# A change to a kernel

A Trainium2 kernel in raw Bass. Each change is traced through the code before it is run; then its result is given, and at the end why.

## The inputs

The reference program's inputs, by name, type and shape:

~~~text
x: float32 [100000, 64]
src: int32 [50000]
dst: int32 [50000]
edge_type_8: int32 [50000]
node_type_4: int32 [100000]
L0_gnn_k_lin: float32 [4, 64, 64]
L0_gnn_q_lin: float32 [4, 64, 64]
L0_gnn_v_lin: float32 [4, 64, 64]
L0_gnn_a_lin: float32 [4, 64, 64]
L0_gnn_rel_att: float32 [8, 64, 64]
L0_gnn_rel_msg: float32 [8, 64, 64]
L0_gnn_rel_pri: float32 [8]
L0_gnn_skip: float32 [4]
L1_gnn_proj_cosim: float32 [64, 64]
L1_gnn_W_ffn: float32 [64, 64]
L1_gnn_b_ffn: float32 [64]
L2_gnn_W0: float32 [64, 128]
L2_gnn_b0: float32 [128]
L2_gnn_W1: float32 [128, 64]
L2_gnn_b1: float32 [64]
L3_gnn_Wq: float32 [64, 64]
L3_gnn_bq: float32 [64]
L3_gnn_Wk: float32 [64, 64]
L3_gnn_bk: float32 [64]
L3_gnn_Wv: float32 [64, 64]
L3_gnn_bv: float32 [64]
L3_gnn_Wo: float32 [64, 64]
L3_gnn_bo: float32 [64]
L3_gnn_Wf: float32 [64, 64]
L3_gnn_bf: float32 [64]
L3_gnn_gamma: float32 [64]
L3_gnn_beta: float32 [64]
~~~

## The kernel

This version passes the check below. Parts that the changes do not touch are left out, as marked.

~~~python
from contextlib import ExitStack
import numpy as np
import concourse.bass as bass
from concourse import mybir
P = 128
D = 64
NODES = 100000
EDGES = 50000
GE = 512
TU = GE // P
U = 3
AHEAD = 6
NG = -(-EDGES // GE)
EP = NG * GE
# ... lines 15 to 19 left out
TW = 68
# ... lines 21 to 52 left out
    def back(self, lag):
        return Step(self.n - lag, self.k + (self.s - lag) // self.u, (self.s - lag) % self.u, self.u)
    def on(self):
        return not isinstance(self.n, int) or 0 <= self.n < NG
# ... lines 57 to 63 left out
def wait(eng, sem, value, passed=None):
    if isinstance(value, int) and value <= 0:
        return
    eng.wait_ge(sem, value)
    if passed is not None and not isinstance(value, int):
        eng.sem_inc(passed, 1)
class Chain:
    def __init__(self, eng, sem, step, per):
        self.eng, self.sem, self.base, self.per, self.i = eng, sem, step.n * per, per, 0
    def link(self, ins):
        self.i += 1
        assert self.i <= self.per
        ins.then_inc(self.sem, 1)
        self.eng.wait_ge(self.sem, self.base + self.i)
    def put(self, ins):
        self.i += 1
        assert self.i <= self.per
        ins.then_inc(self.sem, 1)
    def join(self):
        self.eng.wait_ge(self.sem, self.base + self.i)
    def end(self):
        assert self.i == self.per, (self.i, self.per)
class Norm:
    def __init__(self, sb, sem, name, rows):
        self.rows = rows
        self.sum = sb(f"{name}_sum", [P, rows], F32)
        self.cent = sb(f"{name}_cent", [P, rows, D], F32)
        self.sq = sb(f"{name}_sq", [P, rows, D], F32)
        self.ss = sb(f"{name}_ss", [P, rows], F32)
        self.std = sb(f"{name}_std", [P, rows], F32)
        self.rstd = sb(f"{name}_rstd", [P, rows], F32)
        self.centered = sem(f"{name}_centered")
        self.squared = sem(f"{name}_squared")
        self.summed = sem(f"{name}_summed")
        self.rooted = sem(f"{name}_rooted")
        self.chain = sem(f"{name}_chain")
    def over(self, small):
        return small[:, :].unsqueeze(2).broadcast_to([P, self.rows, D])
    def total(self, v, x):
        return v.tensor_reduce(self.sum[:, :], x, AX, ALU.add)
    def shift(self, v, x):
        v.scalar_tensor_tensor(out=self.cent[:, :, :], in0=self.over(self.sum), scalar=-1.0 / D, in1=x,
                               op0=ALU.mult, op1=ALU.add).then_inc(self.centered, 1)
# ... lines 107 to 109 left out
    def square(self, a, st):
        a.wait_ge(self.centered, st.n + 1)
        wait(a, self.summed, st.n)
        a.activation(self.sq[:, :, :], self.cent[:, :, :], ACT.Square).then_inc(self.squared, 1)
# ... lines 114 to 119 left out
    def sumsq(self, v, st):
        v.wait_ge(self.squared, st.n + 1)
        v.tensor_reduce(self.ss[:, :], self.sq[:, :, :], AX, ALU.add).then_inc(self.summed, 1)
    def root(self, a, st, eps):
        a.wait_ge(self.summed, st.n + 1)
        a.activation(self.std[:, :], self.ss[:, :], ACT.Sqrt, bias=eps, scale=1.0 / D).then_inc(self.rooted, 1)
    def recip(self, v, c, st):
        v.wait_ge(self.rooted, st.n + 1)
        c.link(v.reciprocal(self.rstd[:, :], self.std[:, :]))
    def relu_to(self, v, out):
        return v.scalar_tensor_tensor(out=out, in0=self.cent[:, :, :], scalar=0.0, in1=self.over(self.rstd),
                                      op0=ALU.max, op1=ALU.mult)
class Small:
    def __init__(self, s, name, rows=RN):
        self.rows = rows
        self.sum, self.ss, self.std, self.rstd = [s.sb(f"{name}_{n}", [P, rows]) for n in ("sum", "ss", "std", "rstd")]
        self.sq = s.sb(f"{name}_sq", [P, rows, D])
        self.squared, self.summed, self.rooted, self.inverted = [
            s.sem(f"{name}_{n}") for n in ("squared", "summed", "rooted", "inverted")]
    def over(self, small):
        return small[:, :].unsqueeze(2).broadcast_to([P, self.rows, D])
    def square(self, a, cent, st):
        wait(a, self.summed, st.n)
        a.activation(self.sq[:, :, :], cent, ACT.Square).then_inc(self.squared, 1)
    def sumsq(self, v, st):
        v.wait_ge(self.squared, st.n + 1)
        wait(v, self.rooted, st.n)
        v.tensor_reduce(self.ss[:, :], self.sq[:, :, :], AX, ALU.add).then_inc(self.summed, 1)
    def root(self, a, st, eps):
        a.wait_ge(self.summed, st.n + 1)
        wait(a, self.inverted, st.n)
        a.activation(self.std[:, :], self.ss[:, :], ACT.Sqrt, bias=eps, scale=1.0 / D).then_inc(self.rooted, 1)
    def recip(self, v, st):
        v.wait_ge(self.rooted, st.n + 1)
        v.reciprocal(self.rstd[:, :], self.std[:, :]).then_inc(self.inverted, 1)
class Scope:
# ... lines 156 to 162 left out
    def sb(self, name, shape, dt=F32):
        return self.ctx.enter_context(self.nc.sbuf_tensor(f"{self.tag}_{name}", shape, dt))
    def ps(self, name, shape, dt=F32):
        return self.ctx.enter_context(self.nc.psum_tensor(f"{self.tag}_ps_{name}", shape, dt))
# ... lines 167 to 173 left out
def edge_rows(table, at, width=D):
    return table[bass.ds(at, GE), :].rearrange("(u p) f -> p u f", p=P)
# ... lines 176 to 189 left out
    e.VT = dram("vt", [D, EP])
    e.U1 = dram("u1", [2 * EP, D])
# ... lines 192 to 205 left out
        e.pe_passed, e.sp_passed, e.pool_passed = [keep.sem(f"{n}_passed") for n in ("pe", "sp", "pool")]
        e.cst = keep.sb("consts", [P, CONST_W])
        e.wts = keep.sb("weights", [P, WEIGHT_W])
        e.C = {n: e.cst[:, a:b] for n, (a, b) in CONST_AT.items()}
        e.W = {n: e.wts[:, a:b] for n, (a, b) in WEIGHT_AT.items()}
# ... lines 211 to 224 left out
        e.ptrs = keep.sb("ptrs", [P, CH, 2])
# ... lines 226 to 241 left out
def tables(nc, e, dst_row, chunk_id, edge_id, src_idx, dst_idx, node_type, consts, weights):
    UT = 9
    NB = -(-CH // P)
    with ExitStack() as ctx:
# ... lines 246 to 268 left out
        loaded, chain, turned, carried, stored, back = [s.sem(n) for n in
# ... lines 270 to 272 left out
        x_in, copied, typed, row_out = s.sems("x_in", UT), s.sem("copied"), s.sem("typed"), s.sems("row_out", UT)
        types_in, cleared = s.sem("types_in"), s.sem("cleared")
        with nc.Block() as block:
# ... lines 276 to 306 left out
            def _(act):
                act.wait_ge(weights_in, 16)
                act.activation(sig[0:D, :], e.W["skip"][0:D, :], ACT.Sigmoid).then_inc(sig_e, 1)
                def body(st):
                    if st.on():
                        act.wait_ge(copied, st.n + 1)
                        act.wait_ge(typed, st.n + 1)
# ... lines 314 to 318 left out
            def _(v):
# ... lines 320 to 322 left out
                def link(ins):
                    n[0] += 1
                    ins.then_inc(chain, 1)
                    v.wait_ge(chain, n[0])
# ... lines 327 to 333 left out
                v.wait_ge(turned, 1)
# ... lines 335 to 347 left out
                att = e.W["att"].rearrange("p (c m) -> p c m", c=4)
                pri = e.W["pri"].unsqueeze(2).broadcast_to([P, 4, D])
                link(v.tensor_tensor(att, att, pri, ALU.mult))
                link(v.tensor_scalar(e.W["att"], e.W["att"], 1.0 / 8.0, None, ALU.mult))
# ... lines 352 to 377 left out
                        link(v.scalar_tensor_tensor(out=total[:, :], in0=wide[:, :], scalar=e.C["ident"][:, third:third + 1],
                                                    in1=total[:, :], op0=ALU.mult, op1=ALU.add))
# ... lines 380 to 385 left out
                def body(st):
                    if st.on():
# ... lines 388 to 390 left out
                        v.tensor_copy(row[st.s][:, :, D], types[:, bass.ds(st.n * RN, RN)]).then_inc(typed, 1)
# ... lines 392 to 406 left out
            def _(pe):
                wait(pe, loaded, 80, e.pe_passed)
                wait(pe, local_done, 1, e.pe_passed)
                pe.transpose(pt[0:1, :], start[:, CH - 1:CH], e.C["ident"]).then_inc(turned, 1)
                wait(pe, row_done, 1, e.pe_passed)
                pe.matmul(pc[:, :], rows[0:1, 0:P], e.C["ones"][0:1, 0:1], start=True, stop=True).then_inc(carried, 1)
# ... lines 413 to 418 left out
class Dense:
# ... lines 420 to 428 left out
        self.hx, self.f1 = one("hx"), one("f1")
        self.h2t, self.h3t = s.sb("dh2t", [P, GE]), s.sb("dh3t", [P, GE])
        self.hid = s.sb("dhid", [P, 2, GE])
# ... lines 432 to 443 left out
    def on(self, b):
        return 0 <= b.n < self.count
# ... lines 446 to 449 left out
    def sync(self, sp, st):
        if self.on(st):
            wait(sp, self.x2_done, st.n - (U - 1), self.e.sp_passed)
            sp.dma_start(self.xin[st.s][:, :, :], node_rows(self.e.x, self.at(st))).then_inc(self.x_in[st.s], 16)
        b = st.back(2)
        if self.on(b):
            wait(sp, self.h2_done, b.n + 1, self.e.sp_passed)
            sp.dma_start(node_rows(self.e.U2, self.at(b) + EP), self.h2[b.s][:, :, :]).then_inc(self.h2_out[b.s], 16)
        b = st.back(4)
        if self.on(b):
            wait(sp, self.h3_done, b.n + 1, self.e.sp_passed)
            wait(sp, self.h3_rows, b.n + 1, self.e.sp_passed)
            sp.dma_start(node_rows(self.e.U3, self.at(b) + EP), self.h3[b.s][:, :, :]).then_inc(self.h3_out[b.s], 16)
        b = st.back(6)
        if self.on(b):
            wait(sp, self.x4_done, b.n + 1, self.e.sp_passed)
            sp.dma_start(node_rows(self.e.out, self.at(b)), self.x4[b.s][:, :, :]).then_inc(self.x4_out[b.s], 16)
    def sync_end(self, sp):
        for sems in (self.h2_out, self.h3_out, self.x4_out):
            for i in range(U):
                wait(sp, sems[i], 16 * len(range(i, self.count, U)), self.e.sp_passed)
    def vector(self, v, st, part):
        e, d, d1, f, f1, g = self.e, st, st.back(1), st.back(2), st.back(3), st.back(4)
        n2, n3, n4 = self.n2, self.n3, self.n4
        if part == 0:
# ... lines 475 to 488 left out
            if self.on(d):
                v.wait_ge(self.x2_done, d.n + 1)
                wait(v, self.c2_done, d.n)
                v.tensor_reduce(n2.sum[:, :], self.x2[d.s][:, :, :], AX, ALU.add).then_inc(self.total2, 1)
            if self.on(g):
                n4.sumsq(v, g)
        if part == 1:
# ... lines 496 to 501 left out
            if self.on(f):
# ... lines 503 to 505 left out
                wait(v, self.hx_done, f.n - (U - 1))
                v.tensor_tensor(self.x3[f.s][:, :, :], self.ps_m[:, :, 0, :], self.x2[f.s][:, :, :], ALU.add).then_inc(self.x3_done, 1)
            if self.on(g):
                wait(v, self.x4_done, g.n)
                v.tensor_tensor(self.hx[:, :, :], self.ps_h[:, :, 1, :], self.x3[g.s][:, :, :], ALU.add).then_inc(self.hx_done, 1)
        if part == 2:
# ... lines 512 to 515 left out
            if self.on(g):
                v.wait_ge(n4.inverted, g.n + 1)
                v.tensor_tensor(self.f1[:, :, :], self.ps_h[:, :, 0, :], n4.over(n4.rstd), ALU.mult).then_inc(self.f1_done, 1)
            if self.on(f):
                n3.sumsq(v, f)
        if part == 3:
            if self.on(g):
# ... lines 523 to 525 left out
                v.wait_ge(self.hx_done, g.n + 1)
                wait(v, self.x4_out[g.s], 16 * g.k)
                v.tensor_tensor(self.x4[g.s][:, :, :], self.f1[:, :, :], self.hx[:, :, :], ALU.add).then_inc(self.x4_done, 1)
    def scalar(self, a, st, part):
        e, d, f, g, d1, f1 = self.e, st, st.back(2), st.back(4), st.back(1), st.back(3)
        eps = e.C["eps"]
        def scale_rows(n, cent, h, b, out, done, rows):
            a.wait_ge(n.inverted, b.n + 1)
            wait(a, out[b.s], 16 * b.k)
            for j in range(rows):
                m = a.activation(h[b.s][:, j, :], cent[:, j, :], ACT.Relu, scale=n.rstd[:, j:j + 1])
            m.then_inc(done, 1)
        if part == 0:
            if self.on(d1):
                scale_rows(self.n2, self.c2[d1.s], self.h2, d1, self.h2_out, self.h2_done, RN)
            if self.on(g):
                a.wait_ge(self.h_ready, g.n + 1)
                self.n4.square(a, self.ps_h[:, :, 0, :], g)
            if self.on(f1):
                scale_rows(self.n3, self.c3[f1.n % 2], self.h3, f1, self.h3_out, self.h3_done, RN - self.ON_V)
        if part == 1:
            if self.on(d1):
                a.wait_ge(self.t2, d1.n + 1)
                a.copy(self.h2t[:, :], self.ps_t2[:, :]).then_inc(self.t2_kept, 1)
            if self.on(g):
                self.n4.root(a, g, eps)
            if self.on(d):
                a.wait_ge(self.c2_done, d.n + 1)
                self.n2.square(a, self.c2[d.s][:, :, :], d)
        if part == 2:
            if self.on(f1):
                a.wait_ge(self.t3, f1.n + 1)
                a.copy(self.h3t[:, :], self.ps_t3[:, :]).then_inc(self.t3_kept, 1)
            if self.on(f):
                a.wait_ge(self.c3_done, f.n + 1)
                self.n3.square(a, self.c3[f.n % 2][:, :, :], f)
            if self.on(d1):
                for half in range(2):
                    a.wait_ge(self.hid_ready, 2 * d1.n + half + 1)
                    a.activation(self.hid[:, half, :], self.ps_hid[half][:, :], ACT.Relu, bias=e.W["b0"]).then_inc(self.hid_kept, 1)
        if part == 3:
            if self.on(d):
                self.n2.root(a, d, eps)
            if self.on(f):
                self.n3.root(a, f, eps)
    def tensor(self, pe, st, part):
        e, m2, d, f = self.e, st.back(2), st.back(1), st.back(3)
        passed = e.pe_passed
        def turn(ps, rows):
            for c in range(4):
                m = pe.transpose(ps[:, c * P:(c + 1) * P], rows[:, 2 * c:2 * c + 2, :].rearrange("p a f -> p (a f)"),
                                 e.C["ident"])
            return m
        if part == 0:
            if self.on(m2):
# ... lines 581 to 583 left out
                for j in range(RN):
                    a, c = j % 2, j // 2
                    if j % 4 == 0:
                        pe.matmul(self.ps_m[:, j:j + 4, :, :], e.ones3[:, :], e.bias_m[:, :, :, :], start=True, stop=False,
                                  skip_group_check=True)
                    m = pe.matmul(self.ps_m[:, j, :, :], self.hid[:, a, c * P:(c + 1) * P], e.w1_pair[:, :, :],
                                  start=False, stop=(j % 4 == 3), skip_group_check=True)
# ... lines 591 to 601 left out
        if part == 2:
            if self.on(d):
                wait(pe, self.t2_kept, d.n + 1, passed)
                for half in range(2):
                    wait(pe, self.hid_kept, 2 * (d.n - 1) + half + 1, passed)
                    pe.matmul(self.ps_hid[half][:, :], e.W["w0"][64 * half:64 * half + 64, :],
                              self.h2t[64 * half:64 * half + 64, :], start=True, stop=True).then_inc(self.hid_ready, 1)
        if part == 3:
            if self.on(f):
                wait(pe, self.t3_kept, f.n + 1, passed)
                wait(pe, self.hx_done, f.n, passed)
                wait(pe, self.f1_done, f.n, passed)
                for bank in range(2):
                    pe.matmul(self.ps_h[:, 4 * bank:4 * bank + 4, :, :], e.ones3[:, :], e.bias_h[:, :, :, :],
                              start=True, stop=False, skip_group_check=True)
                    for c in (2 * bank, 2 * bank + 1):
                        m = pe.matmul(self.ps_h[:, 2 * c:2 * c + 2, :, :], self.h3t[:, c * P:(c + 1) * P],
                                      e.W["wf2"], start=False, stop=(c % 2 == 1), skip_group_check=True)
# ... lines 620 to 622 left out
def dense(nc, e, count):
    with ExitStack() as ctx:
# ... lines 625 to 629 left out
        xd = [s.sb(f"xd{i}", [P, TU, TW]) for i in range(XU)]
# ... lines 631 to 635 left out
        with nc.Block() as block:
            @block.gpsimd
            def _(pool):
                pairs = e.T0.rearrange("n (a b) -> (n a) b", b=2)
                PACE = 6
                for c in range(CH):
                    if c % PACE == 0:
                        wait(pool, den.x2_done, c // PACE, e.pool_passed)
                    if c % PACE == PACE // 2:
                        wait(pool, den.f1_done, c // PACE - 4)
                    pool.indirect_dma_start(pairs, bass.IndirectOffsetOnAxis(ap=e.scat_ptr[:, c:c + 1], axis=0),
                                            e.ptr_pay[:, c, :], None, bounds_check=NP * TW // 2 - 1,
                                            oob_is_err=False).then_inc(ptr_out, 16)
                wait(pool, ptr_out, 16 * CH, e.pool_passed)
                first = -(-CH // PACE)
                for k, b in enumerate(early):
                    i = k % XU
                    wait(pool, xd_out[i], 16 * (k // XU), e.pool_passed)
                    for u in range(TU):
# ... lines 655 to 660 left out
                        pool.indirect_dma_start(xd[i][:, u, :], None, e.T0,
                                                bass.IndirectOffsetOnAxis(ap=e.gather0[:, b, TU + u:TU + u + 1], axis=0),
                                                bounds_check=NP - 1, oob_is_err=False).then_inc(gathered[i], 16)
            @block.sync
            def _(sp):
                for n in range(count + 6):
                    den.sync(sp, den.step(n))
                    for k in stored_at(n):
                        i = k % XU
                        wait(sp, gathered[i], 16 * TU * (k // XU + 1), e.sp_passed)
                        sp.dma_start(edge_rows(e.XD, early[k] * GE, TW), xd[i][:, :, :]).then_inc(xd_out[i], 16)
                den.sync_end(sp)
                for i in range(XU):
                    wait(sp, xd_out[i], 16 * len(range(i, len(early), XU)), e.sp_passed)
            @block.vector
            def _(v):
                for n in range(den.steps()):
                    for part in range(den.PARTS):
                        den.vector(v, den.step(n), part)
            @block.scalar
            def _(a):
                for n in range(den.steps()):
                    for part in range(den.PARTS):
                        den.scalar(a, den.step(n), part)
            @block.tensor
            def _(pe):
                for n in range(den.steps()):
                    for part in range(den.PARTS):
                        den.tensor(pe, den.step(n), part)
def scores(nc, e):
    with ExitStack() as ctx:
        s = Scope(nc, ctx, "sc")
# ... lines 693 to 719 stand in the diff
        with nc.Block() as block:
            @block.gpsimd
            def _(pool):
# ... lines 723 to 729 stand in the diff
                                                bass.IndirectOffsetOnAxis(ap=e.gather0[:, b.n, u:u + 1], axis=0),
                                                bounds_check=NP - 1, oob_is_err=False).then_inc(gathered[i], 16)
                    if b.n in LATE:
                        wait(pool, type_kept, b.n - (U - 1), e.pool_passed)
                        wait(pool, xd_out[i], 16 * (late_of(b.n) - 1), e.pool_passed)
                        for u in range(TU):
                            pool.indirect_dma_start(xg[i][:, TU + u, :], None, e.T0,
                                                    bass.IndirectOffsetOnAxis(ap=e.gather0[:, b.n, TU + u:TU + u + 1], axis=0),
                                                    bounds_check=NP - 1, oob_is_err=False).then_inc(dst_in[i], 16)
                run_groups(pool, body, U, 0)
            @block.sync
            def _(sp):
                def body(st):
                    if st.on():
# ... lines 744 to 750 stand in the diff
                    b = st.back(1)
# ... lines 752 to 764 stand in the diff
                    wait(sp, rows_kept, 2 * b + 2, e.sp_passed)
                    for to, rows in ((e.logit, lrows), (e.dtype_row, trows)):
                        sp.dma_start(to[b * P * P:(b * P + n) * P].rearrange("(r p) -> r p", p=P), rows[0:n, b, :]).then_inc(l_out, 16)
                wait(sp, l_out, 32 * NB, e.sp_passed)
                for sems in (h_out, v_out):
                    for i in range(U):
                        wait(sp, sems[i], 16 * len(range(i, NG, U)), e.sp_passed)
                for i in range(U):
                    wait(sp, xd_out[i], 16 * len([b for b in LATE if b % U == i]), e.sp_passed)
            @block.vector
# ... lines 775 to 781 stand in the diff
                    if st.on():
                        v.wait_ge(gathered[st.s], 16 * TU * (st.k + 1))
                        if st.n in LATE:
                            v.wait_ge(dst_in[st.s], 16 * TU * late_of(st.n))
                        else:
                            v.wait_ge(xd_in[st.s], 16 * early_of(st.n))
                        c.put(nrm.total(v, xg[st.s][:, :, 0:D]))
                    if b.on():
                        v.wait_ge(q_ready, b.n + 1)
                        v.wait_ge(et_in[b.s], 16 * (b.k + 1))
                        wait(v, r_ready, b.n)
# ... lines 793 to 825 stand in the diff
            def _(a):
                def body(st):
# ... lines 828 to 846 stand in the diff
                        for u in range(TU):
# ... lines 848 to 855 stand in the diff
                    n = min(P, CH - b * P)
                    a.copy(lrows[0:n, b, :], ps_t[0:n, b, 0:P]).then_inc(rows_kept, 1)
                    a.copy(trows[0:n, b, :], ps_t[0:n, b, P:2 * P]).then_inc(rows_kept, 1)
            @block.tensor
            def _(pe):
# ... lines 861 to 899 stand in the diff
                for b in range(NB):
                    n = min(P, CH - b * P)
                    pe.transpose(ps_t[0:n, b, 0:P], lmajor[:, b * P:b * P + n], e.C["ident"])
                    m = pe.transpose(ps_t[0:n, b, P:2 * P], tmajor[:, b * P:b * P + n], e.C["ident"])
                m.then_inc(l_turned, 1)
def softmax(nc, e):
    with ExitStack() as ctx:
        s = Scope(nc, ctx, "sm")
        lg, a1, a2, a3, a4, m = [s.sb(n, [P, CH]) for n in ("lg", "a1", "a2", "a3", "a4", "m")]
        ones = s.sb("ones", [P, CH])
        ends = s.sb("ends", [1, 2, P])
        srcs = s.sb("srcs", [P, NG, TU])
        carried = s.sb("carried", [1, P + 1])
        carry = s.sb("carry", [P, 1])
        eid = s.sb("eid", [P, CH], I32)
        eidf = s.sb("eidf", [P, CH])
        ps_a, ps_b, ps_c = s.ps("a", [1, P]), s.ps("b", [1, P]), s.ps("c", [P, 1])
        loaded, stored, chain, p_ready, iot = s.sem("loaded"), s.sem("stored"), s.sem("chain"), s.sem("pr"), s.sem("iot")
        local, turned, row_done, back, alpha_done = [s.sem(n) for n in ("local", "turned", "row", "back", "alpha")]
        max_done = s.sem("maxd")
        with nc.Block() as block:
            @block.sync
            def _(sp):
                sp.dma_start(lg[:, :], e.logit.rearrange("(p j) -> p j", j=CH)).then_inc(loaded, 16)
                wait(sp, alpha_done, 1, e.sp_passed)
                sp.dma_start(e.alpha.rearrange("(p j) -> p j", j=CH), a1[:, :]).then_inc(stored, 16)
                wait(sp, stored, 16, e.sp_passed)
# ... lines 927 to 934 left out
            def _(pe):
                for i in range(4):
# ... lines 937 to 940 left out
                    pe.transpose(ps_a[:, :], val[:, col:col + 1], e.C["ident"])
                    pe.transpose(ps_b[:, :], pre[:, col:col + 1], e.C["ident"]).then_inc(turned, 1)
                    wait(pe, row_done, i + 1, e.pe_passed)
                    row = carried[0:1, 0:P] if i % 2 == 0 else carried[0:1, 1:P + 1]
                    pe.matmul(ps_c[:, :], row, e.C["ones"][0:1, 0:1], start=True, stop=True).then_inc(back, 1)
            @block.vector
            def _(v):
                n = [0]
                def link(ins):
                    n[0] += 1
                    ins.then_inc(chain, 1)
                    v.wait_ge(chain, n[0])
                def seg_scan(i, val, pre, x, is_max):
                    rev = slice(None, None, -1 if i % 2 else 1)
# ... lines 955 to 961 left out
                    v.wait_ge(turned, i + 1)
# ... lines 963 to 994 left out
                link(v.reciprocal(a1[:, :], a1[:, :]))
# ... lines 996 to 998 left out
                last, frst = e.ptrs[:, :, 0], e.ptrs[:, :, 1]
# ... lines 1000 to 1006 left out
                choose(e.idx1, last, eidf[:, :], EP)
                choose(e.idxsd, frst, eidf[:, :], 0)
                link(v.tensor_copy(srcs[:, :, :], e.gather0[:, :, 0:TU]))
                choose(e.idx2, last, srcs[:, :, :].rearrange("p a b -> p (a b)"), EP)
def attend(nc, e):
    with ExitStack() as ctx:
# ... lines 1013 to 1016 left out
        xd = slots("xd", [P, TU, TW])
# ... lines 1018 to 1021 left out
        hx = slots("hx", [P, TU, 2 * D])
        xh = slots("xh", [P, GE])
        ps_m = [s.ps(f"m{i}", [P, GE]) for i in range(U)]
        ps_y = [s.ps(f"y{i}", [P, TU, D]) for i in range(2)]
        ps_t = s.ps("t", [P, GE])
        nrm = s.norm("n", TU)
        v_in, et_in, al_in, same_in, dty_in, xd_in, h_out, xh_out = [
            s.sems(n) for n in ("v", "et", "al", "sa", "dt", "xd", "ho", "xho")]
        vx_done, m_ready, am_done, agg_done, aggx_done, y_ready, x1_kept, h_done, turned, kept = [
            s.sem(n) for n in ("vx", "mr", "am", "ag", "agx", "yr", "x1", "h", "tu", "kept")]
        with nc.Block() as block:
            @block.sync
            def _(sp):
                def body(st):
                    i, at = st.s, st.n * GE
                    if st.on():
                        wait(sp, vx_done, st.n - (U - 1), e.sp_passed)
                        for half in range(2):
                            sp.dma_start(vin[i][half * D:(half + 1) * D, :], e.VT[:, bass.ds(at, GE)]).then_inc(v_in[i], 16)
                        sp.dma_start(et[i][:, :], over_parts(e.etype_row, at, P)).then_inc(et_in[i], 16)
                    b = st.back(1)
                    if b.on():
                        wait(sp, aggx_done, b.n - (U - 1), e.sp_passed)
# ... lines 1045 to 1047 left out
                        wait(sp, y_ready, b.n - (U - 1), e.sp_passed)
                        sp.dma_start(xd[b.s][:, :, :], edge_rows(e.XD, b.n * GE, TW)).then_inc(xd_in[b.s], 16)
                run_groups(sp, body, U, 1)
            @block.vector
            def _(v):
                def body(st):
                    b, g = st.back(2), st.back(4)
                    def rel_mask(r):
                        return v.scalar_tensor_tensor(out=vx[st.s][:, r, :], in0=et[st.s][:, :], scalar=e.C["rels"][:, r:r + 1],
# ... lines 1057 to 1061 left out
                    if g.on():
                        v.wait_ge(y_ready, g.n + 1)
                        nrm.total(v, ps_y[g.n % 2][:, :, :]).then_inc(nrm.chain, 1)
# ... lines 1065 to 1069 left out
                    if g.on():
                        v.wait_ge(nrm.chain, 2 * g.n + 1)
                        v.wait_ge(x1_kept, g.n + 1)
                        wait(v, h_done, g.n)
# ... lines 1074 to 1089 left out
                    if g.on():
                        v.wait_ge(nrm.rooted, g.n + 1)
                        v.reciprocal(nrm.rstd[:, :], nrm.std[:, :]).then_inc(nrm.chain, 1)
# ... lines 1093 to 1103 left out
            def _(a):
                def body(st):
                    g, t = st.back(4), st.back(5)
                    if g.on():
                        i = g.s
                        a.wait_ge(y_ready, g.n + 1)
                        a.wait_ge(nrm.chain, 2 * g.n + 1)
                        wait(a, turned, g.n - (U - 1))
                        wait(a, h_out[i], 16 * g.k)
                        a.copy(hx[i][:, :, D:2 * D], ps_y[g.n % 2][:, :, :]).then_inc(x1_kept, 1)
                    if t.on():
                        a.wait_ge(turned, t.n + 1)
                        wait(a, xh_out[t.s], 16 * t.k)
                        a.copy(xh[t.s][:, :], ps_t[:, :]).then_inc(kept, 1)
                    if g.on():
                        nrm.sum_squares(a, g)
                    if t.on():
                        a.wait_ge(kept, t.n + 1)
                        a.dma_start(e.XH1[:, bass.ds(t.n * GE, GE)], xh[t.s][:, :]).then_inc(xh_out[t.s], 16)
                    if g.on():
                        nrm.root(a, g, e.C["eps"])
                        a.wait_ge(nrm.chain, 2 * g.n + 2)
                        for u in range(TU):
                            m = a.activation(hx[i][:, u, 0:D], nrm.cent[:, u, :], ACT.Relu, scale=nrm.rstd[:, u:u + 1])
                        m.then_inc(h_done, 1)
                        a.wait_ge(h_done, g.n + 1)
                        a.dma_start(edge_rows(e.U1, g.n * GE), hx[i][:, :, 0:D]).then_inc(h_out[i], 16)
                run_groups(a, body, U, 5)
                for sems in (h_out, xh_out):
# ... lines 1133 to 1135 left out
            def _(pe):
                def body(st):
                    d, f, t = st.back(1), st.back(3), st.back(5)
                    if t.on():
                        wait(pe, h_done, t.n + 1, e.pe_passed)
# ... lines 1141 to 1143 left out
                        m.then_inc(turned, 1)
                    if f.on():
                        ps = ps_y[f.n % 2]
                        wait(pe, aggx_done, f.n + 1, e.pe_passed)
                        wait(pe, xd_in[f.s], 16 * (f.k + 1), e.pe_passed)
                        wait(pe, nrm.centered, f.n - 1, e.pe_passed)
# ... lines 1150 to 1170 left out
def difference(nc, e):
    with ExitStack() as ctx:
# ... lines 1173 to 1177 left out
        prod = [s.sb(f"prod{i}", [D, GE]) for i in range(U)]
# ... lines 1179 to 1184 left out
        scale = s.sb("scale", [P, 1])
        ps_t = [s.ps(f"t{i}", [D, GE]) for i in range(U)]
        ps_p, ps_l, ps_b = s.ps("p", [P, TU, D]), s.ps("l", [D, GE]), s.ps("b", [P, TU, D])
# ... lines 1188 to 1190 left out
        turned, last_done, hb_done, prod_done, diff_done, sd_done = [
            s.sem(n) for n in ("tu", "ld", "hb", "pd", "dd", "sdd")]
        p_ready, c_kept, b_ready, b_kept, sq1, sq2 = [s.sem(n) for n in ("pr", "ck", "br", "bk", "sq1", "sq2")]
        cleared, fin, tot_done, n_ready, gate_done, rooted, clip_done = [
            s.sem(n) for n in ("clr", "fin", "td", "nr", "gd", "rt", "cl")]
        pos = lambda st: st.n * -1 + (NG - 1)
        with nc.Block() as block:
            @block.gpsimd
            def _(pool):
                def body(st):
                    wait(pool, turned, st.n - (AHEAD - 1), e.pool_passed)
                    wait(pool, sq1, st.n - (AHEAD - 1), e.pool_passed)
# ... lines 1203 to 1205 left out
            def _(sp):
                def body(st):
                    if st.on():
                        i, at = st.s, pos(st) * GE
                        wait(sp, sd_done, st.n - (U - 1), e.sp_passed)
                        sp.dma_start(hd[i][:, :], e.XH1[0:D, bass.ds(at, GE)]).then_inc(hd_in[i], 16)
                        sp.dma_start(same[i][:, :], over_parts(e.same_next, at, D)).then_inc(same_in[i], 16)
                    b = st.back(4)
                    if b.on():
                        wait(sp, b_kept, b.n + 1, e.sp_passed)
                        sp.dma_start(edge_rows(e.SD, pos(b) * GE), sdr[b.s][:, :, :]).then_inc(sd_out[b.s], 16)
                run_groups(sp, body, U, 4)
                for i in range(U):
                    wait(sp, sd_out[i], 16 * len(range(i, NG, U)), e.sp_passed)
            @block.vector
            def _(v):
                v.memset(nacc[D:P, :, :], 0.0).then_inc(cleared, 1)
                def body(st):
                    b = st.back(1)
                    if b.on():
                        v.wait_ge(turned, b.n + 1)
                        v.wait_ge(hb_done, b.n + 1)
                        wait(v, p_ready, b.n - (U - 1))
                        v.tensor_tensor(prod[b.s][:, :], ps_t[b.s][:, :], hb[b.s][:, :], ALU.mult).then_inc(prod_done, 1)
# ... lines 1230 to 1236 left out
                    if b.on():
                        v.wait_ge(prod_done, b.n + 1)
                        v.tensor_tensor(ps_t[b.s][:, :], ps_t[b.s][:, :], hb[b.s][:, :], ALU.subtract).then_inc(diff_done, 1)
# ... lines 1240 to 1254 left out
                def link(ins):
                    n[0] += 1
                    ins.then_inc(fin, 1)
                    v.wait_ge(fin, n[0])
# ... lines 1259 to 1261 left out
                v.wait_ge(rooted, 1)
# ... lines 1263 to 1271 left out
            def _(a):
                def body(st):
                    b = st.back(2)
                    if st.on():
# ... lines 1276 to 1278 left out
                        a.activation(junk_s[:, :, :], hs[r.s][:, :, :], ACT.Square,
                                     accum_out=nacc[:, 0, bass.ds(st.n, 1)]).then_inc(sq1, 1)
                    if b.on():
                        a.wait_ge(b_ready, b.n + 1)
                        wait(a, sd_out[b.s], 16 * b.k)
                        a.copy(sdr[b.s][:, :, :], ps_b[:, :, :]).then_inc(b_kept, 1)
# ... lines 1285 to 1329 left out
def propagate(nc, e):
    with ExitStack() as ctx:
# ... lines 1332 to 1340 left out
        ps_t, ps_x = [s.ps(f"t{i}", [D, GE]) for i in range(U)], [s.ps(f"x{i}", [P, TU, D]) for i in range(U)]
        ps_f = s.ps("f", [D, GE])
        nrm = s.norm("n", TU)
        gathered = s.sems("g", AHEAD)
        same_in, x1_in, x2_out, h2_out = [s.sems(n) for n in ("sa", "x1", "x2", "h2")]
        gm_done, turned, agg_done, f_ready, relu_done, x2_done, x_ready, h_done = [
# ... lines 1347 to 1452 left out
def mlp(nc, e):
    with ExitStack() as ctx:
# ... lines 1455 to 1461 left out
        hid = s.sb("hid", [P, GE])
        x3 = [s.sb(f"x3{i}", [D, GE]) for i in range(U)]
        hx = [s.sb(f"hx{i}", [P, TU, 2 * D]) for i in range(U)]
        xh = [s.sb(f"xh{i}", [P, GE]) for i in range(U)]
        ps_t = [s.ps(f"t{i}", [D, GE]) for i in range(U)]
# ... lines 1467 to 1469 left out
        nrm = s.norm("n", TU)
        gathered = s.sems("g", AHEAD)
        own_in, same_in, x2_in, h_out, xh_out = [s.sems(n) for n in ("own", "sa", "x2", "ho", "xo")]
        t_ready, o_ready, agg_done, hh_done, h1_ready, hid_done, h2_ready, x3_done = [
            s.sem(n) for n in ("tr", "or", "ag", "hh", "h1", "hid", "h2", "x3")]
        x_ready, x_kept, h_done, hx_turned, kept, last_done = [s.sem(n) for n in ("xr", "xk", "hd", "ht", "kp", "ld")]
# ... lines 1476 to 1603 left out
def heads(nc, e):
    with ExitStack() as ctx:
# ... lines 1606 to 1610 left out
        ht = s.sb("ht", [D, GE])
        qt = [s.sb(f"qt{i}", [D, GE]) for i in range(U)]
        vt = [s.sb(f"vt{i}", [D, GE]) for i in range(U)]
        prod = s.sb("prod", [D, GE])
# ... lines 1615 to 1624 left out
        ps_t, ps_q, ps_k, ps_v, ps_s = s.ps("t", [D, GE]), s.ps("q", [D, GE]), s.ps("k", [D, GE]), s.ps("v", [D, GE]), s.ps("s", [P, GE])
        ps_h = [s.ps(f"h{i}", [P, TU, 2 * D]) for i in range(U)]
        nrm = s.norm("n", TU)
# ... lines 1628 to 1825 left out
    for half in range(2):
# ... lines 1827 to 1839 left out
    for half in range(2):
        put("w0", i["L2_gnn_W0"], half * D)
        for copy in range(2):
# ... lines 1843 to 1853 left out
    for half in range(2):
# ... lines 1855 to 1892 left out
~~~

## The check

Each version is built for the chip and then run in the instruction-level simulator with its race detector on. The run must end, and the outputs must be finite and agree with the reference within bounds. A version can fail by a data race, a semaphore race, a deadlock, NaN or inf, wrong values, a read of memory that it has not written, or a refusal by the build. The simulator fills memory that was never written with NaN and refuses most reads of bytes that still belong to an earlier tile. The race detector takes semaphore waits and drains, with what follows from them, as order. Queue order serves between TensorE's matmuls and transposes, except in the row-tile case below; on another engine it does not order a compute instruction's write after an earlier compute instruction's read, whatever the distance. It also counts as data races, when nothing orders them, two engines on one PSUM bank and 32-partition quadrant, reads included; two matmuls from different row tiles of one tiling mode into one bank and quadrant; and two Pool instructions in which different Q7 cores both read or both write the same 16 partitions, the cores being counted from each operand's start partition. A wait on an engine's compute instruction covers its earlier compute instructions. Most reads of SBUF or PSUM bytes last written under another tensor's name are refused, padding included.

## Change 1, to the kernel above

~~~diff
--- before.py
+++ after.py
@@ -693,27 +693,30 @@
         R = 2 * TU
         NB = -(-CH // P)
         xg = [s.sb(f"xg{i}", [P, R, TW]) for i in range(U)]
-        hid = [s.sb(f"h{i}", [P, R, D]) for i in range(U)]
-        onehot = s.sb("onehot", [P, R, 4])
+        hid = [s.sb(f"h{i}", [P, TU, D]) for i in range(U)]
+        cent = [s.sb(f"cent{i}", [P, R, D]) for i in range(2)]
+        rstd = [s.sb(f"rstd{i}", [P, R]) for i in range(2)]
+        onehot, typed = s.sb("onehot", [P, R, 4]), s.sb("typed", [P, R, 4])
         hx = [s.sb(f"hx{i}", [P, R, 4, D]) for i in range(U)]
         ht = s.sb("ht", [P, 4, GE])
         et = [s.sb(f"et{i}", [P, GE], I32) for i in range(U)]
         qx = s.sb("qx", [P, 4, GE])
-        kv = [s.sb(f"kv{i}", [P, GE]) for i in range(U)]
-        prod = s.sb("prod", [D, GE])
-        lsum = s.sb("lsum", [P, TU, D])
+        kv = [s.sb(f"v{i}", [D, GE]) for i in range(U)]
+        kk = [s.sb(f"kk{i}", [P, GE]) for i in range(U)]
+        prod = s.sb("prod", [P, GE])
+        lsum = s.sb("lsum", [P, TU, P])
         lmajor, tmajor = s.sb("lmajor", [P, CH]), s.sb("tmajor", [P, CH])
         lrows, trows = s.sb("lrows", [P, NB, P]), s.sb("trows", [P, NB, P])
         type_kept = s.sem("tk")
         ps_t = s.ps("t", [P, 4, GE])
-        ps_q, ps_kv, ps_r, ps_l = s.ps("q", [P, GE]), s.ps("kv", [P, GE]), s.ps("r", [D, GE]), s.ps("l", [P, TU, D])
+        ps_q, ps_kv, ps_r, ps_l = s.ps("q", [P, GE]), s.ps("kv", [P, GE]), s.ps("r", [P, GE]), s.ps("l", [P, TU, P])
         nrm = s.norm("n", R)
         gathered, et_in, h_out, xd_in, v_out = [s.sems(n) for n in ("g", "et", "ho", "xd", "vo")]
         dst_in, xd_out = s.sems("di"), s.sems("xdo")
         early_of = lambda n: len([b for b in range(n % U, n + 1, U) if b not in LATE])
         late_of = lambda n: len([b for b in range(n % U, n + 1, U) if b in LATE])
         l_turned, rows_kept, l_out = s.sem("lt"), s.sem("rk"), s.sem("lo")
-        h_done, hx_done, turned, ht_kept, q_ready, kv_ready = [
+        u_done, hx_done, turned, ht_kept, q_ready, kv_ready = [
             s.sem(n) for n in ("h", "hx", "tu", "hk", "q", "kv")]
         q_used, r_ready, kv_kept, prod_done, l_ready, l_kept = [s.sem(n) for n in ("qu", "rr", "kvk", "pd", "lr", "lk")]
         ptr_c = s.sem("ptr")
@@ -723,7 +726,6 @@
                 def body(st):
                     b = st
                     i = b.s
-                    wait(pool, h_done, b.n - (U - 1), e.pool_passed)
                     wait(pool, ptr_c, b.n - (U - 1), e.pool_passed)
                     for u in range(TU):
                         pool.indirect_dma_start(xg[i][:, u, :], None, e.T0,
@@ -744,7 +746,7 @@
                         wait(sp, q_used, st.n - (U - 1), e.sp_passed)
                         sp.dma_start(et[st.s][:, :], over_parts(e.etype_row, st.n * GE, P)).then_inc(et_in[st.s], 16)
                         if st.n not in LATE:
-                            wait(sp, h_done, st.n - (U - 1), e.sp_passed)
+                            wait(sp, ptr_c, st.n - (U - 1), e.sp_passed)
                             wait(sp, type_kept, st.n - (U - 1), e.sp_passed)
                             wait(sp, xd_out[st.s], 16 * late_of(st.n), e.sp_passed)
                             sp.dma_start(xg[st.s][:, TU:R, :], edge_rows(e.XD, st.n * GE, TW)).then_inc(xd_in[st.s], 16)
@@ -752,13 +754,14 @@
                     if b.on() and b.n in LATE:
                         wait(sp, dst_in[b.s], 16 * TU * late_of(b.n), e.sp_passed)
                         sp.dma_start(edge_rows(e.XD, b.n * GE, TW), xg[b.s][:, TU:R, :]).then_inc(xd_out[b.s], 16)
-                    if b.on():
-                        wait(sp, h_done, b.n + 1, e.sp_passed)
-                        sp.dma_start(edge_rows(e.U1, b.n * GE + EP), hid[b.s][:, 0:TU, :]).then_inc(h_out[b.s], 16)
+                    b = st.back(2)
+                    if b.on():
+                        wait(sp, u_done, b.n + 1, e.sp_passed)
+                        sp.dma_start(edge_rows(e.U1, b.n * GE + EP), hid[b.s][:, :, :]).then_inc(h_out[b.s], 16)
                     b = st.back(3)
                     if b.on():
                         wait(sp, kv_kept, b.n + 1, e.sp_passed)
-                        sp.dma_start(e.VT[:, bass.ds(b.n * GE, GE)], kv[b.s][D:P, :]).then_inc(v_out[b.s], 16)
+                        sp.dma_start(e.VT[:, bass.ds(b.n * GE, GE)], kv[b.s][:, :]).then_inc(v_out[b.s], 16)
                 run_groups(sp, body, U, 3)
                 for b in range(NB):
                     n = min(P, CH - b * P)
@@ -775,7 +778,7 @@
             def _(v):
                 def body(st):
                     b, g = st.back(2), st.back(3)
-                    c = Chain(v, nrm.chain, st, 3)
+                    c = Chain(v, nrm.chain, st, 4)
                     def mask(r):
                         return v.scalar_tensor_tensor(out=qx[:, r, :], in0=et[b.s][:, :], scalar=e.C["rels"][:, r:r + 1],
                                                       in1=ps_q[:, :], op0=ALU.is_equal, op1=ALU.mult)
@@ -793,33 +796,37 @@
                         mask(0)
                     if st.on():
                         c.join()
-                        nrm.shift(v, xg[st.s][:, :, 0:D])
+                        wait(v, u_done, st.n - 1)
+                        wait(v, hx_done, 2 * (st.n - 1))
+                        v.scalar_tensor_tensor(out=cent[st.n % 2][:, :, :], in0=nrm.over(nrm.sum), scalar=-1.0 / D,
+                                               in1=xg[st.s][:, :, 0:D], op0=ALU.mult, op1=ALU.add).then_inc(nrm.centered, 1)
                     if b.on():
                         mask(1)
                         mask(2)
                         mask(3).then_inc(q_used, 1)
+                    if st.on():
+                        nrm.sumsq(v, st)
                     if g.on():
                         v.wait_ge(r_ready, g.n + 1)
                         v.wait_ge(kv_kept, g.n + 1)
                         wait(v, l_ready, g.n)
-                        v.tensor_tensor(prod[:, :], ps_r[:, :], kv[g.s][0:D, :], ALU.mult).then_inc(prod_done, 1)
-                    if st.on():
-                        nrm.sumsq(v, st)
-                        v.tensor_copy(e.ptrs[:, bass.ds(st.n * TU, TU), :], xg[st.s][:, 0:TU, TW - 2:TW]).then_inc(ptr_c, 1)
-                        wait(v, hx_done, st.n)
+                        v.tensor_tensor(prod[:, :], ps_r[:, :], kk[g.s][:, :], ALU.mult).then_inc(prod_done, 1)
+                    if st.on():
+                        wait(v, hx_done, 2 * st.n)
                         c.put(v.tensor_tensor(onehot[:, :, :], e.C["types"].unsqueeze(1).broadcast_to([P, R, 4]),
                                               xg[st.s][:, :, D:D + 1].broadcast_to([P, R, 4]), ALU.is_equal))
-                        nrm.recip(v, c, st)
-                        wait(v, h_out[st.s], 16 * st.k)
-                        nrm.relu_to(v, hid[st.s][:, :, :]).then_inc(h_done, 1)
-                        v.wait_ge(h_done, st.n + 1)
+                        v.tensor_copy(e.ptrs[:, bass.ds(st.n * TU, TU), :], xg[st.s][:, 0:TU, TW - 2:TW]).then_inc(ptr_c, 1)
+                        v.wait_ge(nrm.rooted, st.n + 1)
+                        inv = rstd[st.n % 2]
+                        c.link(v.reciprocal(inv[:, :], nrm.std[:, :]))
+                        c.link(v.tensor_tensor(typed[:, :, :], onehot[:, :, :], inv[:, :].unsqueeze(2).broadcast_to([P, R, 4]), ALU.mult))
                         wait(v, turned, 2 * (st.n - (U - 1)))
                         for r in range(2):
-                            m = v.tensor_tensor(hx[st.s][:, r * TU:(r + 1) * TU, :, :],
-                                                hid[st.s][:, r * TU:(r + 1) * TU, :].unsqueeze(2).broadcast_to([P, TU, 4, D]),
-                                                onehot[:, r * TU:(r + 1) * TU, :].unsqueeze(3).broadcast_to([P, TU, 4, D]),
-                                                ALU.mult)
-                        m.then_inc(hx_done, 1)
+                            half = slice(r * TU, (r + 1) * TU)
+                            v.tensor_tensor(hx[st.s][:, half, :, :],
+                                            cent[st.n % 2][:, half, :].unsqueeze(2).broadcast_to([P, TU, 4, D]),
+                                            typed[:, half, :].unsqueeze(3).broadcast_to([P, TU, 4, D]),
+                                            ALU.mult).then_inc(hx_done, 1)
                         c.end()
                 run_groups(v, body, U, 3)
             @block.scalar
@@ -828,19 +835,31 @@
                     d, b, g = st.back(1), st.back(2), st.back(4)
                     def keep(side):
                         a.wait_ge(turned, 2 * d.n + side + 1)
-                        a.copy(ht[:, 2 * side:2 * side + 2, :], ps_t[:, 2 * side:2 * side + 2, :]).then_inc(ht_kept, 1)
+                        a.activation(ht[:, 2 * side:2 * side + 2, :], ps_t[:, 2 * side:2 * side + 2, :], ACT.Relu).then_inc(ht_kept, 1)
                     if b.on():
                         a.wait_ge(kv_ready, b.n + 1)
                         wait(a, prod_done, b.n - (U - 1))
                         wait(a, v_out[b.s], 16 * b.k)
-                        a.copy(kv[b.s][:, :], ps_kv[:, :]).then_inc(kv_kept, 1)
+                        a.copy(kk[b.s][0:D, :], ps_kv[0:D, :])
+                        a.copy(kk[b.s][D:P, :], ps_kv[0:D, :])
+                        a.copy(kv[b.s][:, :], ps_kv[D:P, :]).then_inc(kv_kept, 1)
                     if d.on():
                         keep(0)
                     if st.on():
-                        nrm.square(a, st)
+                        a.wait_ge(nrm.centered, st.n + 1)
+                        wait(a, nrm.summed, st.n)
+                        a.activation(nrm.sq[:, :, :], cent[st.n % 2][:, :, :], ACT.Square).then_inc(nrm.squared, 1)
                         a.copy(tmajor[:, bass.ds(st.n * TU, TU)], xg[st.s][:, TU:R, D]).then_inc(type_kept, 1)
                     if d.on():
                         keep(1)
+                    if st.on():
+                        nrm.root(a, st, e.C["eps"])
+                    if d.on():
+                        a.wait_ge(nrm.chain, 4 * d.n + 3)
+                        wait(a, h_out[d.s], 16 * d.k)
+                        for u in range(TU):
+                            m = a.activation(hid[d.s][:, u, :], cent[d.n % 2][:, u, :], ACT.Relu, scale=rstd[d.n % 2][:, u:u + 1])
+                        m.then_inc(u_done, 1)
                     if g.on():
                         a.wait_ge(l_ready, g.n + 1)
                         wait(a, l_kept, g.n)
@@ -848,8 +867,6 @@
                             c = g.n * TU + u
                             m = a.activation(lsum[:, u, :], ps_l[:, u, :], ACT.Copy, accum_out=lmajor[:, c:c + 1])
                         m.then_inc(l_kept, 1)
-                    if st.on():
-                        nrm.root(a, st, e.C["eps"])
                 run_groups(a, body, U, 4)
                 a.wait_ge(l_turned, 1)
                 for b in range(NB):
@@ -861,39 +878,39 @@
                 def body(st):
                     d, b, g = st.back(1), st.back(2), st.back(4)
                     if d.on():
-                        wait(pe, hx_done, d.n + 1, e.pe_passed)
                         wait(pe, ht_kept, 2 * d.n, e.pe_passed)
                         for side in range(2):
+                            wait(pe, hx_done, 2 * d.n + side + 1, e.pe_passed)
                             for u in range(TU):
                                 for c in range(2):
                                     m = pe.transpose(ps_t[:, 2 * side + c, u * P:(u + 1) * P],
-                                                     hx[d.s][:, (1 - side) * TU + u, 2 * c:2 * c + 2, :].rearrange("p a f -> p (a f)"),
+                                                     hx[d.s][:, side * TU + u, 2 * c:2 * c + 2, :].rearrange("p a f -> p (a f)"),
                                                      e.C["ident"])
                             m.then_inc(turned, 1)
+                        wait(pe, ht_kept, 2 * d.n + 1, e.pe_passed)
+                        wait(pe, kv_kept, d.n, e.pe_passed)
+                        for c in range(2):
+                            m = pe.matmul(ps_kv[:, :], e.W["kv"][:, c * P:(c + 1) * P], ht[:, c, :], start=(c == 0), stop=(c == 1))
+                        m.then_inc(kv_ready, 1)
+                        wait(pe, ht_kept, 2 * d.n + 2, e.pe_passed)
+                        wait(pe, q_used, d.n, e.pe_passed)
+                        for c in range(2):
+                            m = pe.matmul(ps_q[:, :], e.W["q"][:, c * P:(c + 1) * P], ht[:, 2 + c, :], start=(c == 0), stop=(c == 1))
+                        m.then_inc(q_ready, 1)
+                    if b.on():
+                        wait(pe, q_used, b.n + 1, e.pe_passed)
+                        wait(pe, prod_done, b.n, e.pe_passed)
+                        for r in (0, 2, 1, 3):
+                            half = ps_r[(r // 2) * D:(r // 2) * D + D, :]
+                            m = pe.matmul(half, e.W["att"][:, r * D:(r + 1) * D], qx[:, r, :], start=(r % 2 == 0), stop=(r % 2 == 1),
+                                          skip_group_check=True)
+                        m.then_inc(r_ready, 1)
                     if g.on():
                         wait(pe, prod_done, g.n + 1, e.pe_passed)
                         wait(pe, l_kept, g.n, e.pe_passed)
                         for u in range(TU):
-                            m = pe.transpose(ps_l[:, u, :], prod[:, u * P:(u + 1) * P], e.C["ident"][0:D, 0:D])
+                            m = pe.transpose(ps_l[:, u, :], prod[:, u * P:(u + 1) * P], e.C["ident"])
                         m.then_inc(l_ready, 1)
-                    if d.on():
-                        wait(pe, ht_kept, 2 * d.n + 1, e.pe_passed)
-                        wait(pe, q_used, d.n, e.pe_passed)
-                        for c in range(2):
-                            m = pe.matmul(ps_q[:, :], e.W["q"][:, c * P:(c + 1) * P], ht[:, c, :], start=(c == 0), stop=(c == 1))
-                        m.then_inc(q_ready, 1)
-                    if b.on():
-                        wait(pe, q_used, b.n + 1, e.pe_passed)
-                        wait(pe, prod_done, b.n, e.pe_passed)
-                        for r in range(4):
-                            m = pe.matmul(ps_r[:, :], e.W["att"][:, r * D:(r + 1) * D], qx[:, r, :], start=(r == 0), stop=(r == 3))
-                        m.then_inc(r_ready, 1)
-                    if d.on():
-                        wait(pe, ht_kept, 2 * d.n + 2, e.pe_passed)
-                        wait(pe, kv_kept, d.n, e.pe_passed)
-                        for c in range(2):
-                            m = pe.matmul(ps_kv[:, :], e.W["kv"][:, c * P:(c + 1) * P], ht[:, 2 + c, :], start=(c == 0), stop=(c == 1))
-                        m.then_inc(kv_ready, 1)
                 run_groups(pe, body, U, 4)
                 wait(pe, l_kept, NG)
                 wait(pe, type_kept, NG)
~~~

### Trace

**Step 1. The hunks in order.**
- Allocation: `hid` shrinks to `[P, TU, D]`. `cent` x2, `rstd` x2, `typed` and `kk` x3 are new, and `kv` becomes `[D, GE]`. `prod`, `lsum`, `ps_r` and `ps_l` widen to 128, and `h_done` becomes `u_done`.
- Pool: the `h_done` wait before the gathers goes.
- Sync, loads: the XD load waits on `ptr_c` in place of `h_done`.
- Sync, stores: the U1 store moves from lag 1 to lag 2 and waits on `u_done`. VT is stored from the whole `kv`.
- Vector: `Chain` has 4 links. `shift` is replaced by a write of `cent[n % 2]`, `sumsq` moves ahead of `prod`, `hx` is built from `cent` and `typed`, and `hx_done` counts 2 per group.
- Scalar: `keep` applies Relu, `ps_kv` is copied three ways, `root` moves up, and `hid` is written here.
- Tensor: sides are swapped, kv precedes q, `ps_r` is written in two halves, and the `l_ready` block moves to the end.

**Step 2. Space.** By bytes per partition, `hid` falls 6144 to 3072, `cent` adds 4096, `kk` 6144, `lsum` 1024, `typed` 128 and `rstd` 64: about 8.2 KiB net. The whole total cannot be formed from the printed lines. PSUM is `ps_t` 8 KiB plus four tensors of 2 KiB, exactly 16 KiB, each of the four one bank.

**Step 3. Is the arithmetic preserved?** `rstd` is positive, so relu(cent * rstd * onehot), with Relu applied at the PSUM copy, equals the old product. Side 0 now turns `hx[d.s][:, side * TU + u, ...]`, the source rows, into `ht[:, 0:2]`, which feeds kv. Side 1 feeds q. The logit is now a sum over 128 products: the lower half holds r = 0, 1, the upper r = 2, 3, both against k. `kk` carries k in both halves. `accum_out` over 128 columns gives the same sum.

**Step 4. Do the two groups in bank `ps_r` clear each other?** The order is r = 0, 2, 1, 3 with `start` on 0 and 2. The outputs sit on partitions 0-63 and 64-127. The Trainium skill's PSUM page says a first matmul clears bits in the bank only on the quadrants it writes, so r = 2 leaves the bits of r = 0 alone. Contraction is 128 rows for all four, so there is one row tile. No fault there.

**Step 5. Is `xg` still protected without `h_done`?** Pool waits `ptr_c >= n - 2`, which says the pointer copy of group n - 3 finished. On Vector that copy follows `total`, the `cent` write and `onehot`, all readers of that slot, and a wait covers earlier instructions. Scalar's read of column D touches only `TU:R`, guarded by `type_kept` in both the XD load and the late gather.

**Step 6. `cent`, `rstd`, `typed` reuse.** At n = 2 the write of `cent[0]` waits `u_done >= 1` and `hx_done >= 2`. The first comes after Scalar's Square and Relu of group 0, the second after both `hx` writes of group 0. `rstd[0]` is rewritten later in the same body, so the same waits cover it. `onehot` waits `hx_done >= 2 * n`, which covers the read by `typed` and the reads of `typed`. Chain links: total 1, onehot 2, reciprocal 3, typed 4. `end` asserts 4, and Scalar's `4 * d.n + 3` is the reciprocal. `nrm.sum` is rewritten by the next `total` only after `squared`, which Scalar gave after waiting on `centered`.

**Step 7. `kk` and `kv`.** Group 3 writes slot 0 after `prod_done >= 1` and `v_out[0] >= 16`; `prod` of group 0 and the VT store of group 0 are done. The last copy bears `kv_kept`, covering the two before it. The PE rewrites `ps_kv` after `kv_kept >= d.n`. Ordered.

**Step 8. Store lag on Sync.** At iteration n it waits `u_done >= n - 1`, group n - 2, written by Scalar in iteration n - 1. That iteration needs no load from Sync's iteration n. Scalar's `wait(a, h_out[d.s], 16 * d.k)` looks back three groups, stored by Sync already. No cycle.

**Step 9. The first half of the PE body.** At PE iteration n, the transposes need `hx_done` up to 2n, from Vector iteration n - 1. kv needs `ht_kept >= 2n - 1` and `kv_kept >= n - 1`, both given by Scalar early in iteration n. q needs `keep(1)`, which follows Square of group n, which follows Vector's `centered`; Vector reaches that with `q_ready >= n - 1` and `r_ready >= n - 2`, both from PE iteration n - 1. `q_used >= n - 1` comes from mask(3) before `sumsq`. This half goes through.

**Step 10. Does the moved `l_ready` block still come in time?** The PE now runs, in one body, first the `b` block with `wait(pe, prod_done, b.n, e.pe_passed)`, b = back(2), and only then the `g` block with g = back(4), which ends in `m.then_inc(l_ready, 1)`. Vector's producer has g = back(3): `wait(v, l_ready, g.n)` and then `prod ... .then_inc(prod_done, 1)`.
- n = 2: PE b = 0, the wait on 0 is skipped, and `r_ready` = 1.
- n = 3: PE b = 1 needs `prod_done >= 1`. Vector g = 0 has `l_ready` wait 0, skipped; `r_ready >= 1` and `kv_kept >= 1` hold, so `prod_done` = 1. PE goes on, `r_ready` = 2; its g = -1 is off.
- n = 4: PE b = 2 needs `prod_done >= 2`. That second increment is Vector's g = 1 in iteration 4, which first waits `l_ready >= 1`. The first `l_ready` is PE's g = 0, in iteration 4, behind the `prod_done >= 2` wait.

PE holds at `prod_done >= 2` and Vector at `l_ready >= 1`; each needs the other. No other printed line increments either semaphore. In the old order the `g` block stood before the `b` block, so group 0 was transposed first. The removed position took that order with it.

**Step 11. Can the engines slip past?** Each engine has one instruction stream, and `wait_ge` blocks the instructions behind it. The PE's reordering in the Trainium skill only pulls weight loads ahead of matmuls, not transposes with their increments past a wait. Scalar, Sync and Pool then stall in turn. The number of groups is 98, so iteration 4 is always reached.

**Step 12. Weighing.** Steps 3 to 9 show no race or bad operand in iterations 0 to 4. The ring in step 10 depends on no schedule. The forecast is a hang in `scores` at the fifth iteration, between the PE's `prod_done` wait and Vector's `l_ready` wait.

Verdict before the run: it deadlocks (chance of passing: 3 in 100).

### Result

The version deadlocked.

~~~text
DeadlockException: Deadlock detected!
simulate(): machine quiescent with 42 timeline(s) still parked — deadlock:
  core 0 I-16627: parked on SemWait { wait: SyncWait { sync_type: semaphore, id: 145, ant_name: Some("sc_s_ptr"), wait_mode: sem_ge_imm, wait_value: Some(5), wait_reg: None }, receive_overhead_ns: 8 }
  core 0 I-18502: parked on SemWait { wait: SyncWait { sync_type: semaphore, id: 139, ant_name: Some("sc_s_qu"), wait_mode: sem_ge_imm, wait_value: Some(4), wait_reg: None }, receive_overhead_ns: 0 }
  core 0 I-19470: parked on SemWait { wait: SyncWait { sync_type: semaphore, id: 143, ant_name: Some("sc_s_lr"), wait_mode: sem_ge_imm, wait_value: Some(1), wait_reg: None }, receive_overhead_ns: 7 }
  core 0 I-22472: parked on SemWait { wait: SyncWait { sync_type: semaphore, id: 143, ant_name: Some("sc_s_lr"), wait_mode: sem_ge_imm, wait_value: Some(1), wait_reg: None }, receive_overhead_ns: 8 }
[cut]
~~~

## Trying a fix

Step 10 found it. The two `sc_s_lr` waits for 1 fit `Vector` with g = 1 and `Scalar` with g = 0. `sc_s_qu` at 4 fits Sync's n = 6, `sc_s_ptr` at 5 Pool's n = 7. `l_ready` must precede the `prod_done` wait of the `b` block.

~~~diff
--- before.py
+++ after.py
@@ -898,4 +898,10 @@
                             m = pe.matmul(ps_q[:, :], e.W["q"][:, c * P:(c + 1) * P], ht[:, 2 + c, :], start=(c == 0), stop=(c == 1))
                         m.then_inc(q_ready, 1)
+                    if g.on():
+                        wait(pe, prod_done, g.n + 1, e.pe_passed)
+                        wait(pe, l_kept, g.n, e.pe_passed)
+                        for u in range(TU):
+                            m = pe.transpose(ps_l[:, u, :], prod[:, u * P:(u + 1) * P], e.C["ident"])
+                        m.then_inc(l_ready, 1)
                     if b.on():
                         wait(pe, q_used, b.n + 1, e.pe_passed)
@@ -906,10 +912,4 @@
                                           skip_group_check=True)
                         m.then_inc(r_ready, 1)
-                    if g.on():
-                        wait(pe, prod_done, g.n + 1, e.pe_passed)
-                        wait(pe, l_kept, g.n, e.pe_passed)
-                        for u in range(TU):
-                            m = pe.transpose(ps_l[:, u, :], prod[:, u * P:(u + 1) * P], e.C["ident"])
-                        m.then_inc(l_ready, 1)
                 run_groups(pe, body, U, 4)
                 wait(pe, l_kept, NG)
~~~

At iteration n the `g` block needs `prod_done >= n - 3`, given by Vector in iteration n - 1, and `l_kept >= n - 4`, given by Scalar in iteration n - 1. It then gives `l_ready = n - 3`, so Vector can supply the `prod_done >= n - 2` that the `b` block awaits. The patch allocates nothing. The remaining risk is a race or wrong value after iteration 4 that the hang hid; the slot waits recounted leave none in sight. Chance of passing: 87 in 100.

The patched version passed the check.

The run confirms that the patch ends the deadlock and that bounds, memory and race checks pass through all 98 groups; the patched version was not run on a chip. It is a cure: it reorders existing waits and adds none. It gives up the change's placement of the `g` block last in the PE body, so the `ps_r` matmuls stand behind its `l_kept` wait and transposes again; kv and q keep their new places.

## Why change 1 failed

Rule, from the code: a wait blocks the later instructions of its stream, so two streams stop for good when each waits for an increment behind the other's wait. The same waits stood in the passing kernel, where the `g` block preceded the `b` block in the PE body. A chip would hang too (not run): the Trainium skill's page on debugging hangs names unsatisfiable semaphore waits as a cause.

The trace in hindsight. The forecast was right, and step 10 decided it. Recounted, its values hold, as do the 8384 bytes behind step 2's "about 8.2 KiB net", the sixteen KiB of PSUM, the chain's four links and the waits of steps 5 to 9. Step 11's "Scalar, Sync and Pool then stall in turn" fits the printed waits. The trace named no second fault, and none showed. Step 2 left the total open; the patched version changes no allocation and passes, which settles the space, and, for the simulator only, the races weighed in steps 4 to 7.

To carry over. When a block of waits and increments moves within one engine's software-pipelined body, write out its lag beside those of its neighbours and of the engine it signals, and run the first iteration in which every lagged block is on: here a lag-4 producer moved behind a lag-2 wait whose supplier needs that producer's increment.
